# A change to a kernel

A Trainium2 kernel in Tile for eight cores. Each change is traced through the code before it is run; then its result is given, and at the end why.

## The inputs

From the reference program:

~~~python
kernel_name = 'mk_prb_d1_jaxref_r4_e43d69'
_drawn_inputs = setup_float32
def setup_float32(seed: int=0):
    np.random.seed(seed)
    _w = jnp.asarray
    def _L0_attn_setup():
        import jax, jax.numpy as jnp
        import numpy as np
        import math
        D_MODEL = 256
        NUM_HEADS = 16
        D_HEAD = D_MODEL // NUM_HEADS
        N_FREQ = D_HEAD // 2 + 1
        COMPRESSION_RATIO = 0.5
        def _spectral_filter(t, mask):
            tf = jnp.fft.rfft(t, axis=-1)
            tf = tf * mask
            return jnp.fft.irfft(tf, n=t.shape[-1], axis=-1).astype(t.dtype)
        key = jax.random.key(0)
        k_x, k_qkv, k_out, k_b, k_m = jax.random.split(key, 5)
        B, S = (2, 512)
        x = jax.random.normal(k_x, (B, S, D_MODEL), dtype=jnp.float32)
        w_qkv = jax.random.normal(k_qkv, (D_MODEL, 3 * D_MODEL), dtype=jnp.float32) / math.sqrt(D_MODEL)
        w_out = jax.random.normal(k_out, (D_MODEL, D_MODEL), dtype=jnp.float32) / math.sqrt(D_MODEL)
        b_out = jax.random.normal(k_b, (D_MODEL,), dtype=jnp.float32) * 0.01
        init_logit = math.log(COMPRESSION_RATIO / (1.0 - COMPRESSION_RATIO))
        mask_logits = init_logit + 0.1 * jax.random.normal(k_m, (N_FREQ,), dtype=jnp.float32)
        return {'x': x, 'w_qkv': w_qkv, 'w_out': w_out, 'b_out': b_out, 'mask_logits': mask_logits}
    _L0_attn_in = _L0_attn_setup()
    def _L0_ffn_setup():
        import jax, jax.numpy as jnp
        import numpy as np
        import math
        BETA = 0.9
        THRESHOLD = 1.0
        NUM_STEPS = 5
        ALPHA = 2.0
        @jax.custom_vjp
        def spike_fn(u):
            return (u > 0).astype(u.dtype)
        def _spike_fwd(u):
            return (spike_fn(u), u)
        def _spike_bwd(u, g):
            s = jnp.pi / 2.0 * ALPHA * u
            return (g * (ALPHA / 2.0) / (1.0 + s * s),)
        spike_fn.defvjp(_spike_fwd, _spike_bwd)
        key = jax.random.key(0)
        k1, k2, k3 = jax.random.split(key, 3)
        n_embd = 256
        x = jax.random.normal(k1, (4, 512, n_embd), dtype=jnp.float32)
        W_fc = jax.random.normal(k2, (4 * n_embd, n_embd), dtype=jnp.float32) / math.sqrt(n_embd)
        W_proj = jax.random.normal(k3, (n_embd, 4 * n_embd), dtype=jnp.float32) / math.sqrt(4 * n_embd)
        return {'x': x, 'W_fc': W_fc, 'W_proj': W_proj}
    _L0_ffn_in = _L0_ffn_setup()
    _d = {'L0_attn_x': _L0_attn_in['x'], 'L0_attn_w_qkv': _L0_attn_in['w_qkv'], 'L0_attn_w_out': _L0_attn_in['w_out'], 'L0_attn_b_out': _L0_attn_in['b_out'], 'L0_attn_mask_logits': _L0_attn_in['mask_logits'], 'L0_ffn_W_fc': _L0_ffn_in['W_fc'], 'L0_ffn_W_proj': _L0_ffn_in['W_proj']}
    _x0 = _d['L0_attn_x']
    _d['L0_attn_x'] = jax.random.normal(jax.random.fold_in(jax.random.key(0), 1), (2, 2048, 256), dtype=_x0.dtype)
    del _x0
    return _d
def setup_float32(seed=0):
    import zlib
    import numpy as np
    out = dict(_drawn_inputs(seed))
    spreads = {}
    factors = {'L0_attn_b_out': 7.009, 'L0_attn_mask_logits': 35.705}
    for name, (base, spread) in spreads.items():
        noise = np.random.default_rng([zlib.crc32(name.encode()), seed]).standard_normal(out[name].shape)
        drawn = base * np.exp(spread * noise) if base else spread * noise
        out[name] = jnp.asarray(drawn.astype(out[name].dtype))
    for name, factor in factors.items():
        out[name] = (out[name] * factor).astype(out[name].dtype)
    return out
def setup_inputs():
    return {k: jnp.asarray(v).astype(jnp.bfloat16) for k, v in setup_float32(0).items()}
~~~

## The kernel

This version passes the check below.

~~~python
import math
from contextlib import ExitStack
import ml_dtypes
import numpy as np
import concourse.bass as bass
import concourse.tile as tile
from concourse import mybir
from concourse.kernels.custom_comms.operand import DstId, remote_transfer
from concourse.libnrt import (
    PhysicalAddress,
    get_dma_mask_from_physical,
    logical_to_physical_core_id,
)
BF = mybir.dt.bfloat16
F32 = mybir.dt.float32
I16 = mybir.dt.int16
ALU = mybir.AluOpType
ACTF = mybir.ActivationFunctionType
ET = mybir.EngineType
P = 128
SC = 128.0 / math.log(2.0)
BIAS3 = math.log(3.0) + 0.0011
ONES2 = float(np.array([0x3F803F80], np.uint32).view(np.float32)[0])
GROUPS = [list(range(8))]
SAFE = 60.0
def input_shard_spec():
    return {"L0_attn_x": ("core_a", ("core_b", "hbm"), None)}
def _consts():
    k = np.arange(P)
    ident = np.eye(P, dtype=np.float32)
    sel = np.zeros((P, P), np.float32)
    for m in range(P):
        sel[(m // 32) * 32 + 16 + m % 16, m] = 1.0
    blk = (k[:, None] // 16 == k[None, :] // 16)
    even = ((k // 16) % 2 == 0)[None, :]
    heads = (k[:, None] // 16 == np.arange(32)[None, :] % 8)
    cbf = np.concatenate([ident, sel, blk & even, blk & ~even, heads], 1).astype(np.float32)
    f = np.arange(9)[:, None]
    ang = 2 * np.pi * f * (k % 16)[None, :] / 16
    w = np.full((9, 1), 2.0)
    w[0] = w[8] = 1.0
    gw = w / 64.0 * SC
    cs = np.concatenate([np.cos(ang), np.sin(ang), np.cos(ang) * gw, np.sin(ang) * gw], 1).astype(np.float32)
    return cbf, cs
def _spike_count(y):
    f = np.float32
    m, c = f(0), 0
    for _ in range(5):
        m = f(f(f(0.9) * m) + y) - (f(1) if m - f(1) > 0 else f(0))
        c += m - f(1) > 0
    return c
def _spike_thresholds():
    out = []
    for j in range(1, 6):
        lo, hi = np.float32(0), np.float32(4)
        while np.nextafter(lo, hi) < hi:
            mid = np.float32((np.float64(lo) + np.float64(hi)) / 2)
            if mid == lo or mid == hi:
                break
            lo, hi = (mid, hi) if _spike_count(mid) < j else (lo, mid)
        out.append(float(lo))
    return out
def _phys(arm, logical):
    return logical_to_physical_core_id(logical, arm.node_id_4, trn_type="TRN2")
def _pick(ps, pd, n, taken):
    free = get_dma_mask_from_physical(ps, pd) & ~taken
    got = [e for e in range(16) if free >> e & 1][:n]
    assert len(got) == n
    return sum(1 << e for e in got)
def kernel(tc, ins, outs):
    nc = tc.nc
    out = outs[0]
    x = ins["L0_attn_x"]
    cbf_np, cs_np = _consts()
    with ExitStack() as es:
        cp = es.enter_context(tc.sbuf_pool(name="const", bufs=1))
        sp = es.enter_context(tc.sbuf_pool(name="work", bufs=2))
        pp = es.enter_context(tc.sbuf_pool(name="probs", bufs=24))
        ps = es.enter_context(tc.psum_pool(name="ps", bufs=1))
        pv = es.enter_context(tc.psum_pool(name="pv", bufs=2))
        es.enter_context(tc.manual_schedule(engines={ET.PE, ET.Activation, ET.DVE, ET.SP, ET.Pool}))
        def A1():
            return pv.tile([P, 512], F32, name="acc")
        def S():
            return sbank[int(next(sorder))]
        def SB():
            return S()[:].bitcast(BF)
        sbank = [ps.tile([P, 2, 512], F32, name="s" + str(k)) for k in range(3)]
        sorder = iter("012" + "01201201201201021021201201210210212012012102102012012021012012102102102120120120120101202100210210210210212012012120120120120120120120210210210212")
        def evac(dst, src, eng="D"):
            if eng == "A":
                nc.scalar.copy(dst, src)
            else:
                nc.vector.tensor_copy(dst, src)
        x_sb = cp.tile([P, 4, 256], BF, name="x_sb")
        xv = x[0].rearrange("(p t) d -> p t d", p=P)
        ml = cp.tile([9, 1], BF, name="ml")
        wqkv = cp.tile([P, 2, 768], BF, name="wqkv")
        cbf = cp.tile([P, 544], BF, name="cbf")
        cs = cp.tile([9, 512], F32, name="cs")
        wfc = cp.tile([P, 8, 256], BF, name="wfc")
        wpr = cp.tile([P, 2, 1024], BF, name="wpr")
        b_sb = cp.tile([P, 256], BF, name="b_sb")
        wo = cp.tile([P, 4, 256], BF, name="wo")
        wqv = ins["L0_attn_w_qkv"].rearrange("(k p) n -> p k n", p=P)
        nc.sync.dma_start(out=x_sb[:, 0:2], in_=xv[:, 0:2])
        nc.scalar.dma_start(out=ml[:], in_=ins["L0_attn_mask_logits"].rearrange("(p o) -> p o", o=1))
        nc.scalar.preload_act_table_set("natural_log_exp_and_others")
        nc.sync.dma_start(out=cbf[:], in_=nc.inline_tensor(cbf_np.astype(ml_dtypes.bfloat16), name="c_bf")[:])
        nc.sync.dma_start(out=wqkv[:, :, 0:256], in_=wqv[:, :, 0:256])
        nc.sync.dma_start(out=cs[:], in_=nc.inline_tensor(cs_np, name="c_cs")[:])
        nc.sync.dma_start(out=wqkv[:, :, 256:768], in_=wqv[:, :, 256:768])
        nc.sync.dma_start(out=x_sb[:, 2:4], in_=xv[:, 2:4])
        nc.sync.dma_start(out=wfc[:], in_=ins["L0_ffn_W_fc"].rearrange("(f p) d -> p f d", p=P))
        nc.sync.dma_start(out=wpr[:], in_=ins["L0_ffn_W_proj"].rearrange("(k p) f -> p k f", p=P))
        nc.sync.dma_start(out=b_sb[:], in_=ins["L0_attn_b_out"].rearrange("(o d) -> o d", o=1).broadcast_to([P, 256]))
        ident = cbf[:, 0:P]
        sel = cbf[:, P : 2 * P]
        heads = cbf[:, 4 * P : 4 * P + 32]
        warm = cp.tile([P, 512], BF, name="warm")
        nc.vector.memset(warm[:], 0.0)
        warm_ps = S()
        def warmup(n):
            for _ in range(n):
                nc.tensor.matmul(warm_ps[:, 0, :], lhsT=warm[:, 0:P], rhs=warm[:], start=True, stop=True)
        warmup(8)
        every = cp.tile([P, 8, 4, 256], BF, name="every")
        vaug = cp.tile([P, 4, 4, 16, 32], BF, name="vaug")
        def vaug_ones(s):
            nc.gpsimd.memset(vaug[:, s].rearrange("p t h i -> p (t h i)").bitcast(F32)
                             .rearrange("p (a i) -> p a i", i=16)[:, :, 8:16], ONES2)
        vaug_ones(0)
        kvo = cp.tile([P, 2048], BF, name="kvo")
        kvr = cp.tile([P, 3, 2048], BF, name="kvr")
        peaks = cp.tile([P, 8, 2], F32, name="peaks")
        cc = es.enter_context(tc.collective(replica_groups=GROUPS, shared_outs=[kvr[:], every[:], peaks[:]], sems=7))
        st = cp.tile([P, 4, 6], F32, name="st")
        mv = cp.tile([P, 4, 2], F32, name="mv")
        lnv = cp.tile([P, 4], F32, name="lnv")
        rstd = cp.tile([P, 4], F32, name="rstd")
        xn = cp.tile([P, 4, 256], BF, name="xn")
        xnT = cp.tile([P, 2, 512], BF, name="xnT")
        def stats(h):
            for t in (2 * h, 2 * h + 1):
                nc.vector.bn_stats(st[:, t, :], x_sb[:, t, :])
            for t in (2 * h, 2 * h + 1):
                nc.vector.bn_aggr(mv[:, t, :], st[:, t, :])
        eps = cp.tile([P, 1], F32, name="eps")
        nc.vector.memset(eps[:], 1e-5)
        def rs(h):
            sl = slice(2 * h, 2 * h + 2)
            nc.scalar.activation(lnv[:, sl], mv[:, sl, 1], ACTF.Ln, bias=eps[:, 0:1])
            nc.scalar.activation(rstd[:, sl], lnv[:, sl], ACTF.Exp, scale=-0.5)
        def norm(h):
            for t in (2 * h, 2 * h + 1):
                nc.vector.tensor_scalar(xn[:, t, :], x_sb[:, t, :], mv[:, t, 0:1], rstd[:, t : t + 1], ALU.subtract, ALU.mult)
        nl = cp.tile([9, 1], F32, name="nl")
        m2 = cp.tile([9, 1], F32, name="m2")
        acs = cp.tile([9, 2 * P], F32, name="acs")
        bd = cp.tile([P, 2, P], BF, name="bd")
        wqT = cp.tile([P, 4, P], BF, name="wqT")
        wq2 = cp.tile([P, 2, 512], BF, name="wq2")
        stats(0)
        nc.vector.tensor_scalar(nl[:], ml[:], -1.0, 44.0, ALU.mult, ALU.min)
        nc.scalar.activation(m2[:], nl[:], ACTF.Exp)
        nc.scalar.activation(m2[:], m2[:], ACTF.Ln, bias=1.0)
        nc.scalar.activation(m2[:], m2[:], ACTF.Exp, scale=-2.0)
        nc.vector.tensor_scalar(acs[:], cs[:, 2 * P : 4 * P], m2[:, 0:1], None, ALU.mult)
        rs(0)
        norm(0)
        wqT_ps = pv.tile([P, 1024], BF, name="acc")
        for hf in range(2):
            for kd in range(2):
                nc.tensor.transpose(wqT_ps[:, (hf * 2 + kd) * P : (hf * 2 + kd + 1) * P],
                                    wqkv[:, kd, hf * P : (hf + 1) * P], ident)
        nc.scalar.copy(wqT[:].rearrange("p a b -> p (a b)"), wqT_ps[:, 0:512])
        warmup(1)
        bd_ps = S()
        for j in range(2):
            nc.tensor.matmul(bd_ps[:, 0, 0:P], lhsT=acs[:, j * P : (j + 1) * P], rhs=cs[:, j * P : (j + 1) * P],
                             start=j == 0, stop=j == 1)
        for par in range(2):
            nc.vector.tensor_tensor(bd[:, par, :], bd_ps[:, 0, 0:P], cbf[:, (2 + par) * P : (3 + par) * P], ALU.mult)
        stats(1)
        def wq2_half(hf):
            w_ps = A1()
            for kd in range(2):
                nc.tensor.matmul(w_ps[:, kd * 256 : (kd + 1) * 256], lhsT=wqT[:, hf * 2 + kd, :],
                                 rhs=bd[:].rearrange("p a b -> p (a b)"), start=True, stop=True)
            evac(wq2[:, :, hf * 256 : (hf + 1) * 256], w_ps[:].rearrange("p (k n) -> p k n", k=2), "A" if hf == 0 else "D")
        def xT(h):
            x_ps = pv.tile([P, 1024], BF, name="acc")
            for kd in range(2):
                for t in range(2):
                    nc.tensor.transpose(x_ps[:, kd * 256 + t * P : kd * 256 + (t + 1) * P],
                                        xn[:, 2 * h + t, kd * P : (kd + 1) * P], ident)
            evac(xnT[:, :, h * 256 : (h + 1) * 256], x_ps[:, 0:512].rearrange("p (k n) -> p k n", k=2), "A" if h == 0 else "D")
        def kv(s, lo, hi):
            return kvo[:, lo:hi] if s == 0 else kvr[:, s - 1, lo:hi]
        qT = cp.tile([P, 4, 512], BF, name="qT")
        def kproj(hf, lo, n):
            k_ps = A1()[:] if lo or hf else S()[:, 0, :]
            for kd in range(2):
                nc.tensor.matmul(k_ps[:, 0:n], lhsT=wqkv[:, kd, 256 + hf * P : 256 + (hf + 1) * P],
                                 rhs=xnT[:, kd, lo : lo + n], start=kd == 0, stop=kd == 1)
            evac(kvo[:, hf * 512 + lo : hf * 512 + lo + n], k_ps[:, 0:n])
        def qproj(qds, h, eng="D"):
            q_ps = (A1()[:] if h == 0 else S()[:, 0, :]).rearrange("p (a b) -> p a b", b=256)
            n = len(qds)
            for i, qd in enumerate(qds):
                for kd in range(2):
                    nc.tensor.matmul(q_ps[:, i, :], lhsT=wq2[:, kd, qd * P : (qd + 1) * P],
                                     rhs=xnT[:, kd, h * 256 : (h + 1) * 256], start=kd == 0, stop=kd == 1)
            evac(qT[:, qds[0] : qds[0] + n, h * 256 : (h + 1) * 256], q_ps[:, 0:n, :], eng)
        def vproj(h):
            v_ps = A1()
            for t in range(2):
                for kd in range(2):
                    nc.tensor.matmul(v_ps[:, t * 256 : (t + 1) * 256],
                                     lhsT=xnT[:, kd, (2 * h + t) * P : (2 * h + t + 1) * P], rhs=wqkv[:, kd, 512:768],
                                     start=kd == 0, stop=kd == 1)
            evac(kvo[:, 1024 + h * 512 : 1536 + h * 512], v_ps[:])
        def vaug_fill(s):
            nc.gpsimd.tensor_copy(
                vaug[:, s, :, :, 0:16],
                kv(s, 1024, 2048).rearrange("p (t h i) -> p t h i", t=4, h=16))
        QS = ((0, 256), (256, 128), (384, 128))
        KT = (2, 4, 4)
        probs = {}
        dve_units = [4, 6, 9, 12, 15, 18, 19, 21, 24, 26, 28, 31, 34, 35, 37, 39, 41, 43, 45, 47, 48, 51, 53, 55, 58, 60, 62]
        pool_products = [12, 18, 19, 21, 24, 26, 28, 34, 35, 37, 39, 41, 53, 55, 58]
        def scores(u, i):
            h, qd, s, tp = u
            hf = qd // 2
            q0, qn = QS[h]
            rest = None
            for a in range(2):
                sc = S()
                for k in range(KT[h]):
                    t = KT[h] * tp + k
                    for b in range(2):
                        g = 2 * a + b
                        nc.tensor.matmul(sc[:, b, k * qn : (k + 1) * qn],
                                         lhsT=kv(s, hf * 512 + t * P, hf * 512 + (t + 1) * P)[32 * g : 32 * g + 32],
                                         rhs=qT[32 * g : 32 * g + 32, qd, q0 : q0 + qn],
                                         start=True, stop=True, tile_position=(32 * g, 0))
                if a == 0 and i in dve_units:
                    tt = pp.tile([P, 2, 512], BF, name="T", bufs=3)
                    ee = pp.tile([P, 2, 512], BF, name="E", bufs=6)
                    mm = pp.tile([P, 2, 512], BF, name="M", bufs=6)
                    nc.vector.tensor_scalar(tt[:].bitcast(I16), sc[:], 16384.0, 0.0, ALU.add, ALU.max)
                    probs[u, a] = [ee, mm]
                    rest = (tt, ee, mm)
                else:
                    pt = pp.tile([P, 2, 512], BF, name="pt", bufs=14)
                    nc.scalar.activation(pt[:], sc[:], ACTF.Exp, bias=BIAS3, scale=1.0 / SC)
                    probs[u, a] = [pt]
            def split():
                if rest is not None:
                    tt, ee, mm = rest
                    nc.vector.tensor_scalar(mm[:].bitcast(I16), tt[:].bitcast(I16), 0x7F, 0x3F00, ALU.bitwise_and, ALU.bitwise_or)
                    nc.vector.tensor_scalar(ee[:].bitcast(I16), tt[:].bitcast(I16), 0x7F80, None, ALU.bitwise_and)
                    (nc.gpsimd if i in pool_products else nc.vector).tensor_tensor(mm[:], tt[:], mm[:], ALU.mult)
            return split
        acc = {}
        idle = {5: 0, 6: 0, 7: 1, 8: 0, 9: 0, 10: 0, 11: 1, 13: 0, 14: 0, 15: 4, 16: 1, 17: 0, 18: 1, 20: 0, 22: 3, 23: 0, 24: 1, 25: 0, 26: 0, 27: 1, 28: 0, 29: 0, 30: 1, 31: 1, 32: 1, 33: 1, 34: 3, 35: 0, 36: 1, 37: 0, 38: 1, 39: 0, 40: 1, 41: 1, 43: 1, 44: 1, 45: 0, 46: 1, 47: 0, 48: 0, 49: 0, 50: 4, 51: 1, 52: 0, 53: 0, 55: 1, 56: 1, 57: 0, 58: 0, 59: 0, 60: 0, 61: 0, 62: 4, 63: 0}
        def akey(u):
            h, qd = u[0], u[1]
            return (h, qd // 2)
        npv = {}
        def pvmm(u, i):
            h, qd, s, tp = u
            key = akey(u)
            qn = QS[h][1]
            if key not in acc:
                acc[key] = pv.tile([P, 2, qn], F32, name="acc")
            npv.setdefault(key, 0)
            first, last = npv[key] == 0, npv[key] == (15 if h == 0 else 7)
            ops = []
            for k in range(KT[h]):
                for n in range(2):
                    for g in range(4):
                        lst = probs[u, g // 2]
                        if n < len(lst):
                            ops.append((g, KT[h] * tp + k, lst[n][:, g % 2, k * qn : (k + 1) * qn]))
            seen = [0] * 4
            total = [sum(1 for o in ops if o[0] == g) for g in range(4)]
            for g, t, rhs in ops:
                hd = (qd // 2) * 8 + 2 * g + qd % 2
                nc.tensor.matmul(acc[key][32 * g : 32 * g + 32, qd % 2, :], lhsT=vaug[:, s, t, hd, :], rhs=rhs,
                                 start=first and seen[g] == 0, stop=last and seen[g] == total[g] - 1,
                                 tile_position=(0, 32 * g))
                seen[g] += 1
            if not last:
                for _ in range(idle.get(i, 2) - (max(total) > KT[h])):
                    for m in range(256 // qn):
                        for g in range(4):
                            nc.tensor.matmul(acc[key][32 * g : 32 * g + 32, qd % 2, :], lhsT=warm[:, 0:32],
                                             rhs=warm[:, 0:qn], start=False, stop=False, tile_position=(0, 32 * g))
            npv[key] += 1
        onorm = cp.tile([P, 4, 512], BF, name="onorm")
        later = {}
        def finish(key, i):
            final = i is None
            h, hf = key
            q0, qn = QS[h]
            o = sp.tile([P, 2, qn], BF, name="o")
            r = sp.tile([P, 2, qn], F32, name="r")
            evac(o[:], acc[key][:])
            def inverse():
                d_ps = S()
                nc.tensor.matmul(d_ps[:, 0, 0 : 2 * qn], lhsT=sel, rhs=o[:].rearrange("p a b -> p (a b)"), start=True, stop=True)
                nc.scalar.activation(r[:].rearrange("p a b -> p (a b)"), d_ps[:, 0, 0 : 2 * qn], ACTF.Ln)
                nc.scalar.activation(r[:], r[:], ACTF.Exp, scale=-1.0)
                eng = nc.vector if final else nc.gpsimd
                eng.tensor_tensor(onorm[:, 2 * hf : 2 * hf + 2, q0 : q0 + qn], o[:], r[:], ALU.mult)
            if final:
                inverse()
            else:
                later.setdefault(i + 3, []).append(inverse)
        base = cp.tile([P, 4, 256], F32, name="base")
        wfcT = cp.tile([P, 2, 1024], BF, name="wfcT")
        wprT = cp.tile([P, 8, 256], BF, name="wprT")
        hT = cp.tile([P, 8, 512], BF, name="hT")
        def f_wfc(kd):
            tp = SB()
            for f in range(8):
                nc.tensor.transpose(tp[:, 0, f * P : (f + 1) * P], wfc[:, f, kd * P : (kd + 1) * P], ident)
            evac(wfcT[:, kd, :], tp[:, 0, :])
        def f_wpr(kd):
            tp = SB()
            for f in range(8):
                nc.tensor.transpose(tp[:, 0, f * P : (f + 1) * P], wpr[:, kd, f * P : (f + 1) * P], ident)
            evac(wprT[:, :, kd * P : (kd + 1) * P], tp[:, 0, :].rearrange("p (f b) -> p f b", f=8))
        def f_h(h, p, eng, bank):
            hp = A1()[:] if bank == "A" else S()[:, 0, :]
            sl = slice(256 * h, 256 * h + 256)
            for b in range(2):
                f = 2 * p + b
                for kd in range(2):
                    nc.tensor.matmul(hp[:, b * 256 : (b + 1) * 256], lhsT=wfcT[:, kd, f * P : (f + 1) * P], rhs=xnT[:, kd, sl],
                                     start=kd == 0, stop=kd == 1)
            hr = sp.tile([P, 2, 256], F32, name="hr")
            nc.vector.tensor_scalar(hr[:], hp.rearrange("p (a b) -> p a b", a=2), 0.0, None, ALU.max)
            (nc.vector if eng == "D" else nc.gpsimd).tensor_tensor(hT[:, 2 * p : 2 * p + 2, sl], hr[:], hr[:], ALU.mult)
        y = cp.tile([P, 4, 256], F32, name="y")
        def f_y(h, p, bank):
            yp = A1()[:] if bank == "A" else S()[:, 0, :]
            t, d = 2 * h + p // 2, slice((p % 2) * P, (p % 2) * P + P)
            for f in range(8):
                nc.tensor.matmul(yp[:, 0:P], lhsT=hT[:, f, t * P : (t + 1) * P], rhs=wprT[:, f, d], start=f == 0, stop=f == 7)
            evac(y[:, t, d], yp[:, 0:P])
        xb = cp.tile([P, 4, 256], F32, name="xb")
        cnt = cp.tile([P, 4, 256], F32, name="cnt")
        spk = cp.tile([P, 4, 256], F32, name="spk")
        def f_xb():
            for t in range(4):
                nc.gpsimd.tensor_tensor(xb[:, t, :], x_sb[:, t, :], b_sb[:], ALU.add)
        def scan_ops(h, eng):
            def F(tl):
                return tl[:, 2 * h : 2 * h + 2, :].rearrange("p a b -> p (a b)")
            c, k, yh = F(cnt), F(spk), F(y)
            theta = _spike_thresholds()
            ops = [lambda: (nc.vector if eng == "D" else nc.gpsimd).tensor_scalar(c, yh, theta[0], None, ALU.is_gt)]
            for th in theta[1:]:
                if eng == "D":
                    ops.append(lambda th=th: nc.vector.scalar_tensor_tensor(c, yh, th, c, ALU.is_gt, ALU.add))
                else:
                    ops.append(lambda th=th: nc.gpsimd.tensor_scalar(k, yh, th, None, ALU.is_gt))
                    ops.append(lambda: nc.gpsimd.tensor_tensor(c, c, k, ALU.add))
            return ops
        def scan_end(h):
            sl = slice(2 * h, 2 * h + 2)
            nc.vector.scalar_tensor_tensor(base[:, sl, :], cnt[:, sl, :], 0.2, xb[:, sl, :], ALU.mult, ALU.add)
        def late_loads():
            wov = ins["L0_attn_w_out"].rearrange("(hf j par i) d -> j i hf par d", hf=2, j=4, par=2, i=16)
            for j in range(4):
                for hf in range(2):
                    nc.sync.dma_start(out=wo[32 * j : 32 * j + 16, 2 * hf : 2 * hf + 2, :], in_=wov[j, :, hf])
        mine = cp.tile([P, 4, 256], BF, name="mine")
        opt = {}
        def tiles(h):
            return range(QS[h][0] // P, (QS[h][0] + QS[h][1]) // P)
        def oproj(h, qds):
            if h not in opt:
                opt[h] = A1()[:] if h < 2 else S()[:, 0, :]
            for n, t in enumerate(tiles(h)):
                for qd in qds:
                    nc.tensor.matmul(opt[h][:, n * 256 : (n + 1) * 256], lhsT=onorm[:, qd, t * P : (t + 1) * P],
                                     rhs=wo[:, qd, :], start=qd == 0 and n == 0, stop=qd == 3 and n == len(tiles(h)) - 1)
        def omine(h):
            sl = slice(tiles(h)[0], tiles(h)[-1] + 1)
            nc.vector.tensor_tensor(mine[:, sl, :].rearrange("p a b -> p (a b)"), opt[h][:, 0 : 2 * QS[h][1]],
                                    base[:, sl, :].rearrange("p a b -> p (a b)"), ALU.add)
        ov = out.rearrange("b (c p t) d -> (b c) p t d", c=4, p=P)
        def send():
            pieces = (slice(0, 2), slice(2, 3), slice(3, 4))
            for arm in tc.SwitchCoreId([ET.Pool], n=512):
                me = arm.logical
                r0 = me - me % 8
                for j, sl in enumerate(pieces):
                    if me % 8 == 0:
                        cc.wait_inc(cc.sems[3 + j], 8 * 7, acquire=[every[:, 1:8, sl]])
                    else:
                        pa = PhysicalAddress.from_phys(_phys(arm, r0))
                        m = _pick(arm.pa.phys, pa.phys, 8, 0)
                        cc.remote_dma_fused([remote_transfer(
                            dst_ids=[DstId(rid=pa.rid, pnc=pa.pnc)], dma_engine_mask=m,
                            remote_sem=cc.sems[3 + j].sem, src=mine[:, sl], dst=every[:, me % 8, sl])])
            for arm in tc.SwitchCoreId([ET.SP], n=512):
                if arm.logical % 8 == 0:
                    for sl in pieces:
                        nc.sync.dma_start(out=ov[0, :, sl], in_=mine[:, sl])
                        nc.sync.dma_start(out=ov[1:8, :, sl].rearrange("r p t d -> p r t d"), in_=every[:, 1:8, sl])
        ksq = wpr[:, 0, :]
        qsq = wfc[:].rearrange("p (a c) b -> p a (c b)", a=4)
        peak = cp.tile([P, 2], F32, name="peak")
        top = cp.tile([P, 2], F32, name="top")
        topb = cp.tile([P, 2], BF, name="topb")
        top1 = cp.tile([1, 2], F32, name="top1")
        flag = cp.tile([1, 1], mybir.dt.int32, name="flag")
        def square_k():
            nc.gpsimd.tensor_tensor(ksq, kvo[:, 0:1024], kvo[:, 0:1024], ALU.mult)
        def square_q(h):
            sl = slice(256 * h, 256 * h + 256)
            nc.gpsimd.tensor_tensor(qsq[:, :, sl], qT[:, :, sl], qT[:, :, sl], ALU.mult)
        def norms_k():
            n_ps = A1()
            for g in range(4):
                nc.tensor.matmul(n_ps[32 * g : 32 * g + 32, 0:256], lhsT=heads, rhs=ksq[:, 256 * g : 256 * g + 256],
                                 start=True, stop=True, tile_position=(0, 32 * g))
            nc.vector.tensor_reduce(peak[:, 0:1], n_ps[:, 0:256], mybir.AxisListType.X, ALU.max)
        def norms_q():
            n_ps = A1()
            for g in range(4):
                nc.tensor.matmul(n_ps[32 * g : 32 * g + 32, :], lhsT=heads, rhs=qsq[:, g, :],
                                 start=True, stop=True, tile_position=(0, 32 * g))
            nc.vector.tensor_reduce(peak[:, 1:2], n_ps[:], mybir.AxisListType.X, ALU.max)
        def share_peaks():
            n = cc.remote_dma_broadcast_einops(peaks[:], peak[:], remote_sem=cc.sems[6], repeat="R p f -> S p R f")
            cc.wait_inc(cc.sems[6], n, acquire=[peaks[:]])
        def top_peaks():
            nc.vector.tensor_reduce(top[:], peaks[:].rearrange("p r f -> p f r"), mybir.AxisListType.X, ALU.max)
            nc.vector.tensor_copy(topb[:], top[:])
        def fold_peaks():
            t_ps = A1()
            for n in range(2):
                nc.tensor.matmul(t_ps[0:1, n * P : (n + 1) * P], lhsT=topb[:, n : n + 1], rhs=ident, start=True, stop=True)
            nc.vector.tensor_reduce(top1[:], t_ps[0:1, 0 : 2 * P].rearrange("p (f r) -> p f r", f=2), mybir.AxisListType.X, ALU.max)
        def decide():
            nc.vector.tensor_scalar(flag[:], top1[:, 0:1], top1[:, 1:2], (SAFE * SC) ** 2, ALU.mult, ALU.is_le)
        def exact_attention():
            sc, one = [sbank[0], sbank[2]], A1()
            oneb = one[:].bitcast(BF)
            with tc.sbuf_pool(name="exact", bufs=1) as xp:
                for hf, par in ((0, 0), (0, 1), (1, 0), (1, 1)):
                  with tc.For_i(0, 4) as t:
                      oq = xp.tile([P, 4, 32], BF, name="oq")
                      nc.vector.memset(oq[:], 0.0)
                      qs = xp.tile([P, P], BF, name="qs")
                      nc.vector.tensor_copy(qs[:], qT[:, 2 * hf + par, bass.ds(t * P, P)])
                      for g in range(4):
                          rows = slice(32 * g, 32 * g + 32)
                          for s in range(4):
                              nc.tensor.matmul(sc[s // 2][:, s % 2, :], lhsT=qs[rows, :], rhs=kv(s, hf * 512, hf * 512 + 512)[rows], start=True, stop=True, tile_position=(32 * g, 0))
                          mx = xp.tile([P, 4], F32, name="mx")
                          for n in range(2):
                              nc.vector.tensor_reduce(mx[:, n : n + 1], sc[n][:].rearrange("p a b -> p (a b)"), mybir.AxisListType.X, ALU.max)
                          nc.vector.tensor_tensor(mx[:, 2:3], mx[:, 0:1], mx[:, 1:2], ALU.max)
                          nc.vector.tensor_scalar(mx[:, 3:4], mx[:, 2:3], -1.0 / SC, None, ALU.mult)
                          pr = wfc[:].rearrange("p (a b) c -> p a (b c)", a=2)
                          for n in range(2):
                              nc.scalar.activation(pr[:, n, :], sc[n][:].rearrange("p a b -> p (a b)"), ACTF.Exp, bias=mx[:, 3:4], scale=1.0 / SC)
                          pT = wpr[:].rearrange("p a (b c) -> p a b c", b=8)
                          for n in range(2):
                              for j in range(8):
                                  nc.tensor.transpose(oneb[:, j * P : (j + 1) * P], pr[:, n, j * P : (j + 1) * P], ident)
                              nc.vector.tensor_copy(pT[:, n], oneb.rearrange("p (a b) -> p a b", a=8))
                          for k in range(16):
                              nc.tensor.matmul(one[:, 0:32], lhsT=pT[:, k // 8, k % 8, :], rhs=vaug[:, k // 4, k % 4, hf * 8 + 2 * g + par, :], start=k == 0, stop=k == 15)
                          rd = xp.tile([P, 1], F32, name="rd")
                          nc.vector.reciprocal(rd[:], one[:, 16:17])
                          nc.vector.tensor_scalar(oq[:, g, 0:16], one[:, 0:16], rd[:, 0:1], None, ALU.mult)
                      nc.tensor.transpose(oneb[:, 0:P], oq[:].rearrange("p g i -> p (g i)"), ident)
                      nc.vector.tensor_copy(onorm[:, 2 * hf + par, bass.ds(t * P, P)], oneb[:, 0:P])
            for h in range(2):
                for t in range(2):
                    for qd in range(4):
                        nc.tensor.matmul(sc[h][:, 0, t * 256 : (t + 1) * 256], lhsT=onorm[:, qd, (2 * h + t) * P : (2 * h + t + 1) * P],
                                         rhs=wo[:, qd, :], start=qd == 0 and t == 0, stop=qd == 3 and t == 1)
                nc.vector.tensor_tensor(mine[:, 2 * h : 2 * h + 2, :].rearrange("p a b -> p (a b)"), sc[h][:, 0, :],
                                        base[:, 2 * h : 2 * h + 2, :].rearrange("p a b -> p (a b)"), ALU.add)
        def exchange():
            for arm in tc.SwitchCoreId([ET.Pool], n=512):
                me = arm.logical
                for d in range(1, 4):
                    peer = me - me % 4 + (me % 4 + d) % 4
                    pa = PhysicalAddress.from_phys(_phys(arm, peer))
                    m = _pick(arm.pa.phys, pa.phys, 16, 0)
                    cc.remote_dma_fused([remote_transfer(
                        dst_ids=[DstId(rid=pa.rid, pnc=pa.pnc)], dma_engine_mask=m,
                        remote_sem=cc.sems[d - 1].sem, src=kvo[:], dst=kvr[:, d - 1])])
            vaug_fill(0)
            for s in range(1, 4):
                vaug_ones(s)
            nc.gpsimd.memset(wo[:].rearrange("p a b -> p (a b)").bitcast(F32), 0.0)
            late_loads()
            for s in range(1, 4):
                cc.wait_inc(cc.sems[s - 1], 16, acquire=[kvr[:, s - 1]])
                vaug_fill(s)
            f_xb()
        units = [(0, 2 * hf + par, 0, tp) for hf in range(2) for tp in range(2) for par in range(2)]
        units += [(0, qd, s, tp) for qd in range(4) for s in range(1, 4) for tp in range(2)]
        units += [(c, qd, s, 0) for c in (1, 2) for qd in range(4) for s in range(4)]
        fill = {
            0: [lambda: xT(1), lambda: vproj(0), lambda: kproj(0, 256, 256)],
            1: [lambda: vproj(1), lambda: kproj(1, 0, 512), lambda: exchange()],
            2: [lambda: wq2_half(1), lambda: qproj([2, 3], 0, "D")],
        }
        def add(i, fn):
            fill.setdefault(i, []).append(fn)
        add(56, lambda: scan_end(0))
        for fn in (lambda: oproj(0, range(4)), lambda: omine(0)):
            add(57, fn)
        add(60, lambda: scan_end(1))
        for fn in (lambda: oproj(1, range(4)), lambda: omine(1)):
            add(61, fn)
        add(63, lambda: oproj(2, (0, 1)))
        add(30, square_k)
        for i, fn in zip([5, 7, 23, 25], (lambda: f_wfc(0), lambda: f_wfc(1), lambda: f_wpr(0), lambda: f_wpr(1))):
            add(i, fn)
        for h, hu, he, hm, yu, ym in ((0, [10, 16, 22, 29], "DGGD", "SSSS", [32, 37, 38, 45], "AASA"),
                                      (1, [26, 28, 39, 44], "GGGG", "AAAA", [47, 49, 52, 53], "AAAA")):
            for p in range(4):
                add(hu[p], lambda h=h, p=p, he=he, hm=hm: f_h(h, p, he[p], hm[p]))
                add(yu[p], lambda h=h, p=p, ym=ym: f_y(h, p, ym[p]))
        for n, i in enumerate([6, 13]):
            add(i, lambda n=n: qproj([2 * n, 2 * n + 1], 1))
        for n, i in enumerate([23, 31]):
            add(i, lambda n=n: square_q(n))
        for i, fn in zip([33, 41], (norms_k, lambda: (norms_q(), share_peaks()))):
            add(i, fn)
        for i, fn in zip([51, 55, 58], (top_peaks, fold_peaks, decide)):
            add(i, fn)
        for h, eng, u0, step in ((0, "G", 47, 0.95), (1, "D", 54, 0.65)):
            for n, fn in enumerate(scan_ops(h, eng)):
                add(u0 + int(n * step + 1e-6), fn)
        xT(0)
        warmup(1)
        wq2_half(0)
        warmup(1)
        kproj(0, 0, 256)
        rs(1)
        norm(1)
        warmup(1)
        qproj([0], 0, "A")
        qproj([1], 0, "D")
        warmup(1)
        LAG = 3
        order = {4: 1, 5: 2, 7: 1, 8: 1, 9: 1, 10: 1, 11: 2, 12: 2, 14: 2, 15: 2, 16: 1, 17: 2, 19: 2, 20: 2, 21: 2, 22: 1, 24: 2, 25: 1, 27: 2, 28: 2, 29: 1, 30: 1, 31: 2, 33: 2, 36: 2, 37: 1, 39: 1, 40: 1, 42: 2, 44: 1, 46: 1, 47: 2, 49: 1, 50: 2, 55: 2, 59: 1, 60: 2, 62: 2}
        pend = []
        def drain_one(i):
            e = pend.pop(0)
            pvmm(e, i)
            key = akey(e)
            if npv[key] == (16 if key[0] == 0 else 8):
                finish(key, i)
        for i, u in enumerate(units):
            split = scores(u, i)
            pend.append(u)
            mode = order.get(i, 0)
            if mode:
                split()
            if mode == 2:
                while len(pend) > LAG and i >= 3:
                    drain_one(i)
            for fn in fill.get(i, []) + later.get(i, []):
                fn()
            if not mode:
                split()
            while len(pend) > LAG and i >= 3:
                drain_one(i)
        safe = nc.values_load(flag[0:1, 0:1], engines=[ET.PE, ET.Activation, ET.DVE, ET.Pool, ET.SP], min_val=0, max_val=1)
        while len(pend) > 1:
            drain_one(i)
        with tc.If(safe > 0, preferred_fallthrough_block=True) as fast:
            drain_one(None)
            oproj(2, (2, 3))
            omine(2)
            send()
        with fast.Else():
            exact_attention()
            send()
~~~

## The check

Each version is built for the chip and then run in the instruction-level simulator with its race detector on. The run must end, and the outputs must be finite and agree with the reference within bounds. A version can fail by a data race, a semaphore race, a deadlock, NaN or inf, wrong values, a read of memory that it has not written, or a refusal by the build. The simulator fills memory that was never written with NaN and refuses most reads of bytes that still belong to an earlier tile. Tile gives a tile its slot at its first write; tiles of one tag take their slots in the order in which the code first writes them, while other ready work may be reordered; a deadlock over slots is found when the kernel is built.

## Change 1, to the kernel above

~~~diff
--- before.py
+++ after.py
@@ -86,7 +86,7 @@
         def SB():
             return S()[:].bitcast(BF)
         sbank = [ps.tile([P, 2, 512], F32, name="s" + str(k)) for k in range(3)]
-        sorder = iter("012" + "01201201201201021021201201210210212012012102102012012021012012102102102120120120120101202100210210210210212012012120120120120120120120210210210212")
+        sorder = iter("012" + "012012012012010210212012012102102120120121021020120120210120121021021020120120120121021201020120120120121021020210210210210201201212010210120")
         def evac(dst, src, eng="D"):
             if eng == "A":
                 nc.scalar.copy(dst, src)
@@ -174,7 +174,6 @@
                 nc.tensor.transpose(wqT_ps[:, (hf * 2 + kd) * P : (hf * 2 + kd + 1) * P],
                                     wqkv[:, kd, hf * P : (hf + 1) * P], ident)
         nc.scalar.copy(wqT[:].rearrange("p a b -> p (a b)"), wqT_ps[:, 0:512])
-        warmup(1)
         bd_ps = S()
         for j in range(2):
             nc.tensor.matmul(bd_ps[:, 0, 0:P], lhsT=acs[:, j * P : (j + 1) * P], rhs=cs[:, j * P : (j + 1) * P],
@@ -300,6 +299,10 @@
             npv[key] += 1
         onorm = cp.tile([P, 4, 512], BF, name="onorm")
         later = {}
+        den = cp.tile([P, 2, 256], BF, name="den")
+        nc.gpsimd.memset(den[:].rearrange("p a b -> p (a b)").bitcast(F32), ONES2)
+        minus = cp.tile([P, 1], F32, name="minus")
+        nc.gpsimd.memset(minus[:], -1.0)
         def finish(key, i):
             final = i is None
             h, hf = key
@@ -312,12 +315,16 @@
                 nc.tensor.matmul(d_ps[:, 0, 0 : 2 * qn], lhsT=sel, rhs=o[:].rearrange("p a b -> p (a b)"), start=True, stop=True)
                 nc.scalar.activation(r[:].rearrange("p a b -> p (a b)"), d_ps[:, 0, 0 : 2 * qn], ACTF.Ln)
                 nc.scalar.activation(r[:], r[:], ACTF.Exp, scale=-1.0)
-                eng = nc.vector if final else nc.gpsimd
-                eng.tensor_tensor(onorm[:, 2 * hf : 2 * hf + 2, q0 : q0 + qn], o[:], r[:], ALU.mult)
+                nc.vector.tensor_tensor(onorm[:, 2 * hf : 2 * hf + 2, q0 : q0 + qn], o[:], r[:], ALU.mult)
+            def quotient():
+                nc.gpsimd.tensor_tensor(r[:], den[:, :, 0:qn], minus[:, 0:1].broadcast_to([P, 2, qn]), ALU.pow)
+                nc.gpsimd.tensor_tensor(onorm[:, 2 * hf : 2 * hf + 2, q0 : q0 + qn], o[:], r[:], ALU.mult)
             if final:
                 inverse()
             else:
-                later.setdefault(i + 3, []).append(inverse)
+                for g in range(4):
+                    nc.sync.dma_start(out=den[32 * g : 32 * g + 16, :, 0:qn], in_=o[32 * g + 16 : 32 * g + 32])
+                later.setdefault(i + 3, []).append(quotient)
         base = cp.tile([P, 4, 256], F32, name="base")
         wfcT = cp.tile([P, 2, 1024], BF, name="wfcT")
         wprT = cp.tile([P, 8, 256], BF, name="wprT")
@@ -450,7 +457,7 @@
         def decide():
             nc.vector.tensor_scalar(flag[:], top1[:, 0:1], top1[:, 1:2], (SAFE * SC) ** 2, ALU.mult, ALU.is_le)
         def exact_attention():
-            sc, one = [sbank[0], sbank[2]], A1()
+            sc, one = [sbank[0], sbank[1]], A1()
             oneb = one[:].bitcast(BF)
             with tc.sbuf_pool(name="exact", bufs=1) as xp:
                 for hf, par in ((0, 0), (0, 1), (1, 0), (1, 1)):
~~~

### Trace

1. Hunks, in order.
 - (a) `sorder`: a new digit string, which sets which of the two-bank PSUM tiles `s0..s2` each `S()` returns.
 - (b) One `warmup(1)` before `bd_ps = S()` goes.
 - (c) New const tiles: `den` [128,2,256] bf16, and `minus` [128,1] fp32. Both are memset on Pool.
 - (d) `inverse` now multiplies on `nc.vector` always.
 - (e) New `quotient` on Pool: a `pow` into `r`, then a product into `onorm`.
 - (f) Non-final `finish` issues four SP DMAs from `o` to `den`, and queues `quotient` at i+3.
 - (g) `exact_attention` uses `sbank[0], sbank[1]` in place of 0 and 2.

2. Hunk (a), length: does the iterator run out? `S()` calls before the units are `warm_ps`, `bd_ps` and `kproj(0, 0, 256)`, which makes 3 and matches "012". Scores take 64 units × 2 = 128. `qproj(...,1)` takes 2, `f_wfc`/`f_wpr` 4, `f_h` with "SSSS" 4, `f_y` "AASA" 1, `oproj(2)` 1 and the final `inverse` 1. That totals 141. Five non-final inverses no longer draw a bank, so the old need was 146. The new literal, counted in tens, is fourteen tens and one more digit, 141. It is used up exactly.

3. Hunk (a), contents: can a digit overwrite a live bank? Each score tile has its `tensor_scalar` or `activation` reader emitted inside the same `scores` call. `f_wfc`, `f_wpr`, `f_h`, `f_y` and `qproj` evacuate in the same function. So a later writer of the bank always follows its reader in the code, and the tracker adds the wait. `warm_ps` (bank 0) is never read, so its later writes lose nothing.
 The one long-held result is `opt[2]`. The last four digits are 0,1,2,0: unit 63 scores take 0 and 1, `oproj(2,(0,1))` takes 2, and `inverse` in the fast branch takes 0. Bank tile 2 stays untouched until `oproj(2, (2, 3))` finishes with `stop` at qd 3. The accumulation survives.

4. Could the new order deadlock? On the banks, PE waits for readers emitted earlier, and ACT and DVE wait for matmuls emitted earlier. A manual order follows the code, so every such wait points backward. The `pt`, `T`, `E`, `M` and `acc` tags keep their write sequences. No cycle arises from the digits.

5. Hunk (b): `warmup` writes PSUM that nobody reads. Taking it out drops no needed wait. Closed.

6. Hunk (c): is the memset well formed? `den` flattens to 512 bf16 per partition, and 256 as fp32. `ONES2` holds two bf16 ones, so every element becomes 1.0. Pool writes SBUF, which it may. `minus` is fp32 -1.0. Space: `den` adds 1 KiB and `minus` at most a padded line. The sum of const (about 122 KiB), probs (58 KiB) and work (10 KiB) stays well below the roughly 208 KiB that the Trainium skill's SBUF page gives.

7. Hunk (f): do the DMAs carry the right rows? `vaug` columns 16..31 are ones, so `acc` rows 32g+16..32g+31 hold denominators. For g=0, `o[16:32]` goes to `den[0:16, :, 0:qn]`; for g=3, `o[112:128]` goes to `den[96:112]`. Shapes are [16,2,256] for h=0 and [16,2,128] for h=1, equal on both sides, and partitions come from dim 0. The dtype is bf16 on both sides, so the SP queue needs no cast. These are the rows that `sel` chose: column m took row (m//32)*32+16+m%16.

8. What of rows 32g+16..32g+31? `den` keeps 1.0 there for the whole run, since no DMA names those rows. `onorm` then holds the raw denominator in place of 1. `wo` rows 32j+16..32j+31 come from the zero memset in `exchange`, and `late_loads` fills only `32 * j : 32 * j + 16`. The products are denominator × 0, which is 0 for a finite denominator. `SAFE` 60 bounds scores on the fast path, and 3·e^60 times 2048 is far below the bf16 maximum. So these rows still add nothing.

9. `den` has one buffer: can one key's DMA hit another's read? Key (0,0) owns units 0-3 and 8-19, finishes at i=22, and `quotient` runs at 25. Key (0,1) finishes at 34, read at 37. Key (1,0) goes 42 to 45, (1,1) goes 50 to 53, (2,0) goes 58 to 61. Write, read, write, read alternate in the code. The WAR wait of each SP DMA on the previous Pool `pow`, and the RAW wait of `pow` on all four DMAs, are derived from tile accesses. DMA completion is not queue order, but the waits are on completion counts.

10. Tags `o` and `r` have two slots. The third `o` is written at 42, and the first one's last readers are the four DMAs and the product at 25. `r` is first written in `quotient` in key order, and the final one in `inverse`. No reader of an old slot comes after its new writer.

11. Does `onorm` arrive before its use? `oproj(0)` is at 57, after 37. `oproj(1)` is at 61, after 53. `oproj(2,(0,1))` is at 63, after the `quotient` of (2,0), which is appended to `later[61]`. Final (2,1) writes inside the branch before `oproj(2, (2, 3))`. All fine.

12. Hunk (e): are the Pool operands legal? `den`, `minus`, `o` and `r` are SBUF, so the PSUM ban does not bite; moving `inverse`'s Ln input off this path also removes a PSUM read. `den` is positive everywhere, so den^-1 is finite, computed into fp32 `r` from the same bf16 denominator as before. Is `pow` allowed in a Pool `tensor_tensor`? The Trainium skill does not say. `minus[:, 0:1].broadcast_to([P, 2, qn])` raises a rank-2 view to rank 3; the only other `broadcast_to` in the code keeps its rank. The helper's rule for added dims is not printed, so a refusal there stays open and unproven.

13. Pool after Pool: the Trainium skill's GPSIMD page warns that consecutive Pool instructions do not synchronise the cores. `pow` writes `r`, and the product reads `r` on the same partitions, so each core reads what it wrote, and the tracker sees the dependency besides.

14. SP neighbours: the new DMAs come after `late_loads` and before `send`'s stores, and wait only for `evac` on DVE and an earlier Pool read. Pool's `cc.wait_inc` calls in `exchange` depend on peers' sends, emitted before any of this. No cross-core cycle.

15. Hunk (d): the surviving caller of `inverse` is final, which already used vector. No change in effect.

16. Hunk (g): `opt[2]` now sits in tile 2, so the exact path takes 0 and 1, whose score readers are emitted before the `If`. `exact_attention` reads no `opt[2]`. Consistent with step 3.

17. Weighing: no race, lost bank, unwritten read or cycle was found. The riskiest new access is Pool's read of `den` after four SP DMAs, closed by `nc.sync.dma_start(out=den[32 * g : 32 * g + 16, :, 0:qn], ...)` coming before `later.setdefault(i + 3, []).append(quotient)`, with tracked waits. What remains is a builder refusal of the `pow` or its broadcast operand. The forecast is a pass, with H as the fallback.

Verdict before the run: it passes the check (chance of passing: 75 in 100).

### Result

The version passed the check.

## Why change 1 passed

A near version was refused by the build:

~~~text
AssertionError: tensor_tensor on nc.gpsimd: divide with in0 dt.bfloat16, in1 dt.bfloat16 and out dt.bfloat16 has no Pool-engine datapath: with a floating-point out the Pool engine runs only pow, or add, subtract and mult on floating-point inputs (neuron-cc: NCC_IBIR766 "the Pool engine only supports pow/add/subtract/mult for float TensorTensor", or NCC_IXCG966 / NCC_IXCG083 when in0 is a 32- or 64-bit integer); use nc.vector.tensor_tensor
~~~

From that version to this one:

~~~diff
--- before.py
+++ after.py
@@ -302,4 +302,6 @@
         den = cp.tile([P, 2, 256], BF, name="den")
         nc.gpsimd.memset(den[:].rearrange("p a b -> p (a b)").bitcast(F32), ONES2)
+        minus = cp.tile([P, 1], F32, name="minus")
+        nc.gpsimd.memset(minus[:], -1.0)
         def finish(key, i):
             final = i is None
@@ -316,5 +318,6 @@
                 nc.vector.tensor_tensor(onorm[:, 2 * hf : 2 * hf + 2, q0 : q0 + qn], o[:], r[:], ALU.mult)
             def quotient():
-                nc.gpsimd.tensor_tensor(onorm[:, 2 * hf : 2 * hf + 2, q0 : q0 + qn], o[:], den[:, :, 0:qn], ALU.divide)
+                nc.gpsimd.tensor_tensor(r[:], den[:, :, 0:qn], minus[:, 0:1].broadcast_to([P, 2, qn]), ALU.pow)
+                nc.gpsimd.tensor_tensor(onorm[:, 2 * hf : 2 * hf + 2, q0 : q0 + qn], o[:], r[:], ALU.mult)
             if final:
                 inverse()
~~~

The likeliest place to break was Pool arithmetic in `quotient`. The message states the rule: with a floating-point output, Pool's `tensor_tensor` runs only pow, or add, subtract and mult on floating-point inputs.

The near version issued `nc.gpsimd.tensor_tensor(onorm[...], o[:], den[:, :, 0:qn], ALU.divide)`, and the build refused it, naming divide with bfloat16 inputs and output. The passing version replaces it with two legal instructions. `ALU.pow` raises `den` to the -1.0 held in `minus`, into fp32 `r`; `ALU.mult` then forms `o*r`. `nc.gpsimd.memset(minus[:], -1.0)` writes the exponent beforehand.

The rest holds by code. Rows that no DMA names keep the 1.0 of the `den` memset, so `pow` reads only written values. Those rows of `onorm` meet zero rows of `wo`. `quotient` is queued at `i + 3`, after the four DMAs are issued, and Tile's tracking makes `pow` wait for them. The `den` uses alternate: written at 22, 34, 42, 50, 58 and read at 25, 37, 45, 53, 61. Both Pool instructions start at partition 0, so each core reads the `r` rows it wrote. A chip run is not run.

The trace in hindsight. The forecast was right. Step 12 decided it, though it left `pow` open: "The Trainium skill does not say." The message lists pow as legal, and the pass settles both that and the `broadcast_to` operand for the build.

Step 14 is false twice. It says the DMAs "wait only for `evac` on DVE and an earlier Pool read"; the first four, at unit 22, follow no `pow` and overwrite rows written by the Pool memset of `den`, so that write orders them. It also says "Pool's `cc.wait_inc` calls"; by default these execute nothing on Pool, and accesses to the acquired buffers wait, here `vaug_fill` on Pool and the matmuls on PE that read `kvr`. Step 9's wait "of each SP DMA on the previous Pool `pow`" fails for the same first four DMAs. None of these changes the result.

The unit indices in step 9 and the space terms in step 6 recount as stated. Step 12 also left open the unprinted rule for added dims.

To carry over. To a Pool `tensor_tensor` with a floating-point output applies this: when a reciprocal or division is moved to it, check the ALU operation against its floating-point list (pow, or add, subtract and mult on floating-point inputs) as well as the memory of the operands, and check that every row fed to `pow` was written.
